# A change to a kernel

A Trainium2 kernel in Tile for eight cores. Each change is traced through the code before it is run; then its result is given, and at the end why.

## The inputs

From the reference program:

~~~python
kernel_name = 'mk_vit_tower_postln_d1_tok_img768_r4_ef3a3f'
~~~

The reference program's inputs, by name, type and shape, before any split over the cores:

~~~text
x: bfloat16 [32, 3, 64, 64]
L0_tok_W: bfloat16 [192, 768]
L0_tok_b: bfloat16 [192]
L0_attn_in_proj_w: bfloat16 [4, 768, 192]
L0_attn_conv_w: bfloat16 [4, 384, 4]
L0_attn_conv_b: bfloat16 [4, 384]
L0_attn_x_proj_w: bfloat16 [4, 44, 384]
L0_attn_dt_proj_w: bfloat16 [4, 384, 12]
L0_attn_dt_proj_b: bfloat16 [4, 384]
L0_attn_A_log: bfloat16 [4, 384, 16]
L0_attn_D_param: bfloat16 [4, 384]
L0_attn_out_proj_w: bfloat16 [4, 192, 384]
L0_attn_ln_g: bfloat16 [4, 192]
L0_attn_ln_b: bfloat16 [4, 192]
L0_ffn_Wr: bfloat16 [8, 192]
L0_ffn_Wi: bfloat16 [8, 768, 192]
L0_ffn_bi: bfloat16 [8, 768]
L0_ffn_Wo: bfloat16 [8, 192, 768]
L0_ffn_bo: bfloat16 [8, 192]
~~~

## The kernel

This version passes the check below. Lines that stand in the diff are not repeated here, as marked.

~~~python
import concourse.bass as bass
import concourse.tile as tile
from concourse import mybir
BF = mybir.dt.bfloat16
F32 = mybir.dt.float32
ACT = mybir.ActivationFunctionType
ALU = mybir.AluOpType
PSUM = bass.MemoryType.PSUM
L = 4
DM = 192
DI = 384
NST = 16
R = 12
NTOK = 64
NH = 2
TT = NTOK // NH
NS = TT // 16
GROUPS = [list(range(8))]
def input_shard_spec():
    ax = ("core_a", "core_b", "hbm")
    return {
        "x": (ax, None, None, None),
        "L0_ffn_Wi": (ax, None, None),
        "L0_ffn_bi": (ax, None),
        "L0_ffn_Wo": (ax, None, None),
    }
def kernel(tc, ins, outs):
    nc = tc.nc
    V, S, G, T = nc.vector, nc.scalar, nc.gpsimd, nc.tensor
    act = S.activation
    ins = {k: v[tuple(slice(None) for _ in v.shape)] for k, v in ins.items()}
    outs = [o[tuple(slice(None) for _ in o.shape)] for o in outs]
# ... lines 33 to 39 stand in the diff
        outw = const.tile([96, 2, DI], BF, name="outw")
# ... lines 41 to 54 stand in the diff
        bo = const.tile([8, DM], BF, name="bo")
# ... lines 56 to 101 stand in the diff
        V.memset(eps[:], 1e-5)
        xpad, dA, dblS = [], [], []
        for h in range(NH):
            xp_ = const.tile([128, 3, NS, 19], BF, name=f"xpad{h}")
            V.memset(xp_[:], 0.0)
            xpad.append(xp_)
            da_ = const.tile([128, 3, NST, NS, 16], F32, name=f"dA{h}")
            G.memset(da_[:, :, :, :, 0], 0.0)
            dA.append(da_)
# ... lines 111 to 134 stand in the diff
            psB = mctx.enter_context(tc.tile_pool(name="psB", bufs=2, space=PSUM))
            xacc, pm_, py_ = [], [], []
            for h in range(NH):
                t = psX.tile([128, 512], F32, name=f"xacc{h}")
                T.matmul(t[:], lhsT=zrow[:, 0:128], rhs=zrow[:], start=True, stop=True, skip_group_check=True)
                xacc.append(t)
                pm_.append(psX.tile([128, 512], F32, name=f"pm{h}"))
                py_.append(psX.tile([128, 512], F32, name=f"py{h}"))
# ... lines 143 to 376 stand in the diff
                mv = work.tile([NTOK, 3], F32, name="mv", tag="mv")
                V.bn_stats(st[:], src)
                V.bn_aggr(mv[:, 0:2], st[:])
                act(mv[:, 2:3], mv[:, 1:2], ACT.Ln, bias=eps[0:NTOK])
                act(mv[:, 2:3], mv[:, 2:3], ACT.Exp, scale=-0.5)
                V.tensor_scalar(out=dst, in0=src, scalar1=mv[:, 0:1], scalar2=mv[:, 2:3], op0=ALU.subtract, op1=ALU.mult)
            layernorm(h_sb[:], tacc)
        with ExitStack() as fctx:
            psM = fctx.enter_context(tc.tile_pool(name="psM", bufs=3, space=PSUM))
            psN = fctx.enter_context(tc.tile_pool(name="psN", bufs=1, space=PSUM))
            psQ = fctx.enter_context(tc.tile_pool(name="psQ", bufs=2, space=PSUM))
            pt = psQ.tile([96, 2, NTOK], F32, name="Q", tag="Q")
            for c in range(2):
                T.transpose(pt[:, c, :], h_sb[:, c * 96:(c + 1) * 96], identf[0:NTOK, 0:NTOK])
            hsend = const.tile([97, 2, NTOK], BF, name="hsend")
            V.memset(hsend[96:97], 1.0)
            hTf = const.tile([96, 2, NTOK], F32, name="hTf")
            V.tensor_copy(hsend[0:96], pt[:])
            S.copy(hTf[:], pt[:])
            hall = const.tile([97, 8, 2, NTOK], BF, name="hall")
            with tc.collective(replica_groups=GROUPS, shared_outs=[hall[:]], sems=1) as cc:
                (recv,) = cc.sems
                inc = cc.remote_dma_broadcast_einops(hall[:], hsend[:], remote_sem=recv, repeat="R p c t -> S p R c t")
                cc.wait_inc(recv, inc, acquire=[hall[:]])
            pl = psQ.tile([NTOK, 8], F32, name="Q", tag="Q")
            for c in range(2):
                T.matmul(pl[:], lhsT=hTf[:, c, :], rhs=wrT[:, c, :], start=c == 0, stop=c == 1)
            lg = const.tile([NTOK, 8], F32, name="lg")
            mx = const.tile([NTOK, 8], F32, name="mx")
            sm2 = const.tile([NTOK, 4], F32, name="sm2")
            ex = const.tile([NTOK, 8], F32, name="ex")
            wgt = const.tile([NTOK, 8], BF, name="wgt")
            V.tensor_copy(lg[:], pl[:])
            V.max(mx[:], lg[:])
            V.tensor_scalar(out=sm2[:, 0:1], in0=mx[:, 0:1], scalar1=-1.0, scalar2=None, op0=ALU.mult)
            act(ex[:], lg[:], ACT.Exp, bias=sm2[:, 0:1])
            act(sm2[:, 1:2], mx[:, 1:2], ACT.Exp, bias=sm2[:, 0:1])
            act(sm2[:, 2:3], sm2[:, 1:2], ACT.Ln, bias=1.0)
            act(sm2[:, 3:4], sm2[:, 2:3], ACT.Exp, scale=-1.0)
            V.scalar_tensor_tensor(out=ex[:], in0=lg[:], scalar=mx[:, 1:2], in1=ex[:], op0=ALU.is_ge, op1=ALU.mult)
            V.tensor_scalar(out=wgt[:], in0=ex[:], scalar1=sm2[:, 3:4], scalar2=None, op0=ALU.mult)
            pw = psQ.tile([8, NTOK], BF, name="Q", tag="Q")
            T.transpose(pw[:], wgt[:], ident[0:NTOK, 0:NTOK])
            wT = const.tile([8, NTOK], BF, name="wT")
            V.tensor_copy(wT[:], pw[:])
            pwb = psQ.tile([96, 8, NTOK], F32, name="Q", tag="Q")
            for e in range(8):
                T.matmul(pwb[:, e, :], lhsT=ident[0:8, e:e + 1].to_broadcast([8, 96]), rhs=wT[:], start=True, stop=True)
            wb = const.tile([96, 8, NTOK], BF, name="wb")
            V.tensor_copy(wb[:], pwb[:])
            S.preload_act_table_set("gelu_and_others")
            ff = const.tile([128, 6, 512], BF, name="ff")
            pn = psN.tile([96, 2, 512], F32, name="N", tag="N")
            for f in range(6):
                pm = psM.tile([128, 512], F32, name="M", tag="M")
                for c in range(2):
                    kk = 97 if c == 0 else 96
                    T.matmul(pm[:].rearrange("p (r t) -> p r t", r=8), lhsT=wiT[0:kk, c, f * 128:(f + 1) * 128], rhs=hall[0:kk, :, c, :], start=c == 0, stop=c == 1)
                act(ff[:, f, :], pm[:], ACT.Gelu)
            for f in range(6):
                for o in range(2):
                    T.matmul(pn[:, o, :], lhsT=woT[:, f, o * 96:(o + 1) * 96], rhs=ff[:, f, :], start=f == 0, stop=f == 5)
            S.preload_act_table_set("natural_log_exp_and_others")
            part = const.tile([96, 2, 512], BF, name="part")
            V.tensor_copy(part[:, 0, :], pn[:, 0, :])
            S.copy(part[:, 1, :], pn[:, 1, :])
            got = const.tile([96, 8, 2, NTOK], BF, name="got")
            with tc.collective(replica_groups=GROUPS, shared_outs=[got[:]], sems=1) as cc:
                (recv,) = cc.sems
                inc = cc.remote_dma_broadcast_einops(got[:], part[:], remote_sem=recv, rearrange="R p c (S t) -> S p R c t")
                cc.wait_inc(recv, inc, acquire=[got[:]])
            prod = const.tile([96, 8, 2, NTOK], BF, name="prod")
            V.tensor_tensor(out=prod[:], in0=got[:], in1=wb[:].unsqueeze(2).to_broadcast([96, 8, 2, NTOK]), op=ALU.mult)
            pf = psQ.tile([NTOK, DM], F32, name="Q", tag="Q")
            T.matmul(pf[:], lhsT=wT[:], rhs=bo[:], start=True, stop=False, skip_group_check=True)
            for r in range(8):
                for c in range(2):
                    T.matmul(pf[:, c * 96:(c + 1) * 96], lhsT=prod[:, r, c, :], rhs=ident[0:96, 0:96], start=False, stop=r == 7, skip_group_check=True)
            v = const.tile([NTOK, DM], F32, name="v")
            V.tensor_tensor(out=v[:], in0=pf[:], in1=h_sb[:], op=ALU.add)
            res = const.tile([NTOK, DM], BF, name="res")
            layernorm(res[:], v[:])
            every = const.tile([NTOK, 8, DM], BF, name="every")
            with tc.collective(replica_groups=GROUPS, shared_outs=[every[:]], sems=1) as cc:
                (recv,) = cc.sems
                inc = cc.remote_dma_broadcast_einops(every[:], res[:], remote_sem=recv, repeat="R p f -> S p R f")
                cc.wait_inc(recv, inc, acquire=[every[:]])
            nc.sync.dma_start(out=outs[0].rearrange("(r b) t f -> (b t) r f", r=8), in_=every[:])
~~~

## The check

Each version is built for the chip and then run in the instruction-level simulator with its race detector on. The run must end, and the outputs must be finite and agree with the reference within bounds. A version can fail by a data race, a semaphore race, a deadlock, NaN or inf, wrong values, a read of memory that it has not written, or a refusal by the build. The simulator fills memory that was never written with NaN and refuses most reads of bytes that still belong to an earlier tile. Tile gives a tile its slot at its first write; tiles of one tag take their slots in the order in which the code first writes them, while other ready work may be reordered; a deadlock over slots is found when the kernel is built. The race detector takes semaphore waits and drains, with what follows from them, as order. Queue order serves between TensorE's matmuls and transposes, except in the row-tile case below; on another engine it does not order a compute instruction's write after an earlier compute instruction's read, whatever the distance. It also counts as data races, when nothing orders them, two engines on one PSUM bank and 32-partition quadrant, reads included; two matmuls from different row tiles of one tiling mode into one bank and quadrant; and two Pool instructions in which different Q7 cores both read or both write the same 16 partitions, the cores being counted from each operand's start partition. A wait on an engine's compute instruction covers its earlier compute instructions. Most reads of SBUF or PSUM bytes last written under another tensor's name are refused, padding included.

## Change 1, to the kernel above

~~~diff
--- before.py
+++ after.py
@@ -33,7 +33,6 @@
     from contextlib import ExitStack
     with ExitStack() as ctx:
         const = ctx.enter_context(tc.tile_pool(name="const", bufs=1))
-        S.preload_act_table_set("natural_log_exp_and_others")
         xr = const.tile([16, 3, 1024], BF, name="xr")
         tokw = const.tile([96, 2, 768], BF, name="tokw")
         inw = const.tile([128, 6, DM], BF, name="inw")
@@ -41,14 +40,14 @@
         convw = const.tile([128, L, 3, 4], BF, name="convw")
         xpw = const.tile([44, L, DI], BF, name="xpw")
         dtw = const.tile([128, L, 3, R], BF, name="dtw")
-        dtwT = const.tile([64, L, 3, 128], BF, name="dtwT")
+        dtb = const.tile([128, L, 3], BF, name="dtb")
         alog = const.tile([128, L, 3, NST], BF, name="alog")
         dpar = const.tile([128, L, 3], BF, name="dpar")
         lng = const.tile([TT, L, DM], BF, name="lng")
         rows = const.tile([1, L * DI + L * DM + DM], BF, name="rows")
         o_cb, o_lb, o_tb = 0, L * DI, L * DI + L * DM
         my_in = const.tile([128, 3, DM], BF, name="my_in")
-        my_out = const.tile([96, DI], BF, name="my_out")
+        my_out = const.tile([96, 2, DI], BF, name="my_out")
         wi = const.tile([128, 6, DM], BF, name="wi")
         wo = const.tile([96, 2, 768], BF, name="wo")
         wr = const.tile([8, DM], BF, name="wr")
@@ -56,46 +55,48 @@
         wiT = const.tile([97, 2, 768], BF, name="wiT")
         def ld(out, in_, q=nc.sync):
             q.dma_start(out=out, in_=in_)
-        for b in range(4):
-            ld(xr[b * 4:(b + 1) * 4], ins["x"][b].rearrange("c (h y) w -> h c (y w)", y=16), (nc.sync, nc.scalar)[b % 2])
+        for c in range(3):
+            for b in range(4):
+                if c == 0:
+                    ld(xr[b * 4:(b + 1) * 4], ins["x"][b].rearrange("c (h y) w -> h c (y w)", y=16), (nc.sync, nc.scalar)[b % 2])
         ld(tokw[:], ins["L0_tok_W"].rearrange("(c p) f -> p c f", p=96))
-        ld(inw[:].rearrange("p (s c) h -> p s c h", s=2), ins["L0_attn_in_proj_w"][0].rearrange("(s p c) h -> p s c h", p=128, s=2))
-        ld(rows[:, o_tb:o_tb + DM], ins["L0_tok_b"].unsqueeze(0), nc.scalar)
-        ld(convw[:], ins["L0_attn_conv_w"].rearrange("l (p c) k -> p l c k", p=128), nc.scalar)
-        ld(outw[:], ins["L0_attn_out_proj_w"][0].rearrange("(c p) i -> p c i", p=96))
-        ld(rows[:, o_cb:o_cb + L * DI], ins["L0_attn_conv_b"].rearrange("l d -> (l d)").unsqueeze(0), nc.scalar)
+        ld(inw[:].rearrange("p (s c) h -> p s c h", s=2), ins["L0_attn_in_proj_w"][0].rearrange("(s p c) h -> p s c h", p=128, s=2), nc.scalar)
+        ld(convw[:], ins["L0_attn_conv_w"].rearrange("l (p c) k -> p l c k", p=128))
+        ld(rows[:, o_tb:o_tb + DM], ins["L0_tok_b"].unsqueeze(0))
         xps = ins["L0_attn_x_proj_w"].rearrange("l e i -> e l i")
-        ld(xpw[0:32], xps[12:44])
-        ld(xpw[32:44], xps[0:12])
+        ld(xpw[0:32], xps[12:44], nc.scalar)
+        ld(xpw[32:44], xps[0:12], nc.scalar)
+        ld(rows[:, o_cb:o_cb + L * DI], ins["L0_attn_conv_b"].rearrange("l d -> (l d)").unsqueeze(0))
         ld(dtw[:], ins["L0_attn_dt_proj_w"].rearrange("l (p c) r -> p l c r", p=128))
-        for l in range(L):
-            ld(dtwT[44:45, l], ins["L0_attn_dt_proj_b"][l].rearrange("(p c) -> c p", p=128).unsqueeze(0), (nc.sync, nc.scalar)[l % 2])
+        ld(dtb[:], ins["L0_attn_dt_proj_b"].rearrange("l (p c) -> p l c", p=128))
+        pid = nc.sync.partition_id()
+        ld(my_in[:], ins["L0_attn_in_proj_w"].rearrange("l (s p c) h -> (l s) p c h", p=128, s=2)[bass.ds(pid, 1)].rearrange("o p c h -> (o p) c h"))
         ld(alog[:], ins["L0_attn_A_log"].rearrange("l (p c) n -> p l c n", p=128))
         ld(dpar[:], ins["L0_attn_D_param"].rearrange("l (p c) -> p l c", p=128))
+        ld(outw[:], ins["L0_attn_out_proj_w"][0].rearrange("(c p) i -> p c i", p=96))
+        lay = nc.sync.snap(pid // 2) if hasattr(nc.sync, "snap") else pid // 2
+        ld(my_out[:], ins["L0_attn_out_proj_w"].rearrange("l (s p) i -> l p s i", p=96)[bass.ds(lay, 1)].rearrange("o p s i -> (o p) s i"))
         ld(rows[:, o_lb:o_lb + L * DM], ins["L0_attn_ln_b"].rearrange("l d -> (l d)").unsqueeze(0))
         ld(lng[:], ins["L0_attn_ln_g"].unsqueeze(0).to_broadcast([TT, L, DM]))
-        pid = nc.sync.partition_id()
-        ld(my_in[:], ins["L0_attn_in_proj_w"].rearrange("l (s p c) h -> (l s) p c h", p=128, s=2)[bass.ds(pid, 1)].rearrange("o p c h -> (o p) c h"))
-        ld(my_out[:], ins["L0_attn_out_proj_w"].rearrange("l (s p) i -> (l s) p i", p=96)[bass.ds(pid, 1)].rearrange("o p i -> (o p) i"))
         ld(wi[:], ins["L0_ffn_Wi"][0].rearrange("(p f) h -> p f h", p=128))
         ld(wo[:], ins["L0_ffn_Wo"][0].rearrange("(c p) f -> p c f", p=96))
         ld(wr[:], ins["L0_ffn_Wr"])
         ld(bo[:], ins["L0_ffn_bo"])
         ld(wiT[96:97, 0, :].rearrange("o (f p) -> o f p", f=6), ins["L0_ffn_bi"].rearrange("o (p f) -> o f p", p=128))
+        EN = mybir.EngineType
+        ctx.enter_context(tc.manual_schedule(engines={EN.PE, EN.Activation, EN.DVE, EN.Pool}))
+        S.preload_act_table_set("natural_log_exp_and_others")
         identf = const.tile([128, 128], F32, name="identf")
         ident = const.tile([128, 128], BF, name="ident")
         G.memset(identf[:], 0.0)
         G.affine_select(out=identf[:], in_=identf[:], compare_op=ALU.not_equal, fill=1.0, base=0,
                         pattern=[[-1, 128]], channel_multiplier=1)
-        V.tensor_copy(ident[:], identf[:])
+        zrow = const.tile([1, 512], BF, name="zrow")
+        V.memset(zrow[:], 0.0)
         ones = const.tile([1, NTOK], BF, name="ones")
         V.memset(ones[:], 1.0)
         twos = const.tile([1, NTOK], BF, name="twos")
         V.memset(twos[:], 2.0)
-        ones96 = const.tile([96, 1], BF, name="ones96")
-        V.memset(ones96[:], 1.0)
-        zrow = const.tile([1, 512], BF, name="zrow")
-        V.memset(zrow[:], 0.0)
         c40 = const.tile([128, 1], F32, name="c40")
         V.memset(c40[:], 40.0)
         eps = const.tile([128, 1], F32, name="eps")
@@ -111,24 +112,34 @@
             db_ = const.tile([64, TT], BF, name=f"dblS{h}")
             V.memset(db_[:], 1.0)
             dblS.append(db_)
+        V.tensor_copy(ident[:], identf[:])
+        sel = const.tile([32, NST], BF, name="sel")
+        V.tensor_tensor(out=sel[:], in0=ident[0:32, 0:16], in1=ident[0:32, 16:32], op=ALU.add)
+        sel2 = const.tile([32, 2, 128], BF, name="sel2")
+        selc = const.tile([32, 2], F32, name="selc")
+        V.reduce_sum(selc[:, 0:1], identf[0:32, 0:16], axis=mybir.AxisListType.X)
+        V.reduce_sum(selc[:, 1:2], identf[0:32, 16:32], axis=mybir.AxisListType.X)
+        V.tensor_copy(sel2[:], selc[:].unsqueeze(2).to_broadcast([32, 2, 128]))
         tokT = const.tile([128, 6, DM], BF, name="tokT")
         pT = const.tile([128, 6, NTOK], BF, name="pT")
         pT2 = const.tile([128, 6, NTOK], BF, name="pT2")
         inwT = const.tile([96, 2, 768], BF, name="inwT")
-        outwR = const.tile([128, 3, DM], BF, name="outwR")
-        outC = const.tile([128, L, 3, DM], BF, name="outC")
-        osum = const.tile([128, L, 3], F32, name="osum")
+        junk = const.tile([128, DM], BF, name="junk")
+        outC = const.tile([128, 3, DM], BF, name="outC")
         xpwT = const.tile([128, L, 3, 44], BF, name="xpwT")
-        diag = const.tile([128, L, 3, 4, 128], BF, name="diag")
-        convwf = const.tile([128, L, 3, 4], F32, name="convwf")
+        dtw13 = const.tile([128, L, 3, R + 1], BF, name="dtw13")
+        dtwT = const.tile([64, L, 3, 128], BF, name="dtwT")
+        diag = const.tile([128, L, 3, 5, 128], BF, name="diag")
+        convwf = const.tile([128, L, 3, 5], F32, name="convwf")
         eA = const.tile([128, L, 3, NST], F32, name="eA")
         woT = const.tile([128, 6, DM], BF, name="woT")
         wrT = const.tile([96, 2, 8], F32, name="wrT")
-        WSH = 2 * DI + 3 * 96 + 4
-        wsh = const.tile([128, WSH], BF, name="wsh")
-        wall = const.tile([128, 8, WSH], BF, name="wall")
-        G.memset(wsh[96:128, :], 0.0)
+        wshi = const.tile([96, 2 * DI], BF, name="wshi")
+        walli = const.tile([96, 8, 2 * DI], BF, name="walli")
+        wsho = const.tile([128, 3, DM], BF, name="wsho")
+        wallo = const.tile([128, 8, 3, DM], BF, name="wallo")
         work = ctx.enter_context(tc.tile_pool(name="work", bufs=2))
+        big = ctx.enter_context(tc.tile_pool(name="big", bufs=1))
         h_sb = const.tile([NTOK, DM], F32, name="h_sb")
         with ExitStack() as mctx:
             psX = mctx.enter_context(tc.tile_pool(name="psX", bufs=1, space=PSUM))
@@ -143,234 +154,305 @@
             TOK0 = 2 * TT
             xr2 = const.tile([16, 3, 4, 256], BF, name="xr2")
             for c in range(3):
-                cp = (V.tensor_copy, V.tensor_copy, S.copy)[c]
-                cp(xr2[:, c].rearrange("p w (y x) -> p w y x", y=16), xr[:, c, :].rearrange("p (y w x) -> p w y x", y=16, w=4))
+                V.tensor_copy(xr2[:, c].rearrange("p w (y x) -> p w y x", y=16), xr[:, c, :].rearrange("p (y w x) -> p w y x", y=16, w=4))
             pp = psB.tile([128, 6, NTOK], BF, name="B", tag="B")
             for c in range(3):
                 for yh in range(2):
                     for wx in range(4):
                         T.transpose(pp[:, c * 2 + yh, wx * 16:(wx + 1) * 16], xr2[:, c, wx, yh * 128:(yh + 1) * 128], ident[0:16, 0:16])
             ppv = pp[:].rearrange("p k (w t) -> p k t w", w=4)
-            V.tensor_copy(pT[:].rearrange("p k (t w) -> p k t w", w=4), ppv)
-            S.mul(pT2[:].rearrange("p k (t w) -> p k t w", w=4), ppv, 2.0)
             for k in range(6):
                 cc, yh = k // 2, k % 2
                 if k % 3 == 0:
-                    tw = psB.tile([128, 3, DM], BF, name="B", tag="B")
+                    tw = psB.tile([128, 3, DM], BF, name="B", tag="B") if k == 0 else py_[1][:, 0:288].bitcast(BF).rearrange("p (k d) -> p k d", k=3)
                 for e in range(2):
                     src = tokw[:, e, :].rearrange("p (y x c) -> p c y x", y=16, x=16)[:, cc, yh * 8:(yh + 1) * 8, :]
                     T.transpose(tw[:, k % 3, e * 96:(e + 1) * 96], src, ident[0:96, 0:96])
-                if k % 3 == 2:
-                    (V.tensor_copy if k == 2 else S.copy)(tokT[:, k - 2:k + 1, :], tw[:])
-            for h in range(NH):
+                if k == 2:
+                    S.copy(tokT[:, 0:3, :], tw[:])
+                    V.tensor_copy(pT[:].rearrange("p k (t w) -> p k t w", w=4), ppv)
+                if k == 5:
+                    V.tensor_copy(tokT[:, 3:6, :], tw)
+            S.mul(pT2[:].rearrange("p k (t w) -> p k t w", w=4), ppv, 2.0)
+            def embed(h):
                 ts_ = slice(h * TT, (h + 1) * TT)
                 for c in range(2):
                     dst = xacc[h][0:96, c * TT:(c + 1) * TT]
                     for k in range(6):
                         T.matmul(dst, lhsT=tokT[:, k, c * 96:(c + 1) * 96], rhs=pT[:, k, ts_], start=False, stop=False, skip_group_check=True)
                     T.matmul(dst, lhsT=rows[:, o_tb + c * 96:o_tb + (c + 1) * 96], rhs=ones[:, 0:TT], start=False, stop=True, skip_group_check=True)
-            for c in range(2):
-                t = psB.tile([96, 768], BF, name="B", tag="B")
-                for e in range(6):
-                    T.transpose(t[:, e * 128:(e + 1) * 128], inw[:, e, c * 96:(c + 1) * 96], ident[:])
-                (S.copy if c else V.tensor_copy)(inwT[:, c, :], t[:])
-            V.tensor_copy(convwf[:], convw[:])
-            for c in range(3):
-                for k in range(4):
-                    V.tensor_scalar(out=diag[:, 0, c, k, :], in0=ident[:], scalar1=convwf[:, 0, c, k:k + 1], scalar2=None, op0=ALU.mult)
-            t = psB.tile([128, L * 3, 44], BF, name="B", tag="B")
-            for l in range(L):
+            def prep_in0():
+                for c in range(2):
+                    t = psB.tile([96, 768], BF, name="B", tag="B")
+                    for e in range(6):
+                        T.transpose(t[:, e * 128:(e + 1) * 128], inw[:, e, c * 96:(c + 1) * 96], ident[:])
+                    if c:
+                        S.copy(inwT[:, c, :], t[:])
+                    else:
+                        V.tensor_copy(inwT[:, c, :], t[:])
+            def prep_conv0():
+                V.tensor_copy(convwf[:, :, :, 0:4], convw[:])
                 for c in range(3):
-                    T.transpose(t[:, l * 3 + c, :], xpw[:, l, :].rearrange("e (p c) -> e c p", c=3)[:, c, :], ident[0:44, 0:44])
-            V.tensor_copy(xpwT[:].rearrange("p l c e -> p (l c) e"), t[:])
-            V.tensor_scalar(out=eA[:], in0=alog[:], scalar1=80.0, scalar2=None, op0=ALU.min)
-            act(eA[:], eA[:], ACT.Exp)
-            for g in range(2):
+                    for k in range(4):
+                        V.tensor_scalar(out=diag[:, 0, c, k, :], in0=ident[:], scalar1=convwf[:, 0, c, k:k + 1], scalar2=None, op0=ALU.mult)
+            def prep_xp():
+                t = psB.tile([128, L * 3, 44], BF, name="B", tag="B")
+                for l in range(L):
+                    for c in range(3):
+                        T.transpose(t[:, l * 3 + c, :], xpw[:, l, :].rearrange("e (p c) -> e c p", c=3)[:, c, :], ident[0:44, 0:44])
+                S.copy(xpwT[:].rearrange("p l c e -> p (l c) e"), t[:])
+            def prep_dt(g):
+                if g == 0:
+                    G.tensor_copy(dtw13[:, :, :, 0:R], dtw[:])
+                    G.tensor_copy(dtw13[:, :, :, R], dtb[:])
                 t = psB.tile([64, 2, 3, 128], BF, name="B", tag="B")
                 for l in range(2):
                     for c in range(3):
-                        T.transpose(t[32:44, l, c, :], dtw[:, g * 2 + l, c, :], ident[:])
-                (S.copy if g else V.tensor_copy)(dtwT[32:44, g * 2:g * 2 + 2], t[32:44])
-            def center(l, src):
-                G.tensor_tensor(out=outC[:, l].rearrange("p c (s o) -> p s c o", s=2)[:, 0], in0=src(0), in1=osum[:, l, :].unsqueeze(2).to_broadcast([128, 3, 96]), op=ALU.subtract)
-                G.tensor_tensor(out=outC[:, l].rearrange("p c (s o) -> p s c o", s=2)[:, 1], in0=src(1), in1=osum[:, l, :].unsqueeze(2).to_broadcast([128, 3, 96]), op=ALU.subtract)
-            def prep_out0():
+                        T.transpose(t[32:45, l, c, :], dtw13[:, g * 2 + l, c, :], ident[:])
+                V.tensor_copy(dtwT[32:45, g * 2:g * 2 + 2], t[32:45])
+            def prep_A():
+                V.tensor_scalar(out=eA[:], in0=alog[:], scalar1=80.0, scalar2=None, op0=ALU.min)
+                act(eA[:], eA[:], ACT.Exp)
+                V.tensor_copy(convwf[:, :, :, 4], dpar[:])
+                for c in range(3):
+                    V.tensor_scalar(out=diag[:, 0, c, 4, :], in0=ident[:], scalar1=convwf[:, 0, c, 4:5], scalar2=None, op0=ALU.mult)
+            def prep_diag(l, c):
+                G.tensor_tensor(out=diag[:, l, c], in0=ident[:].unsqueeze(1).to_broadcast([128, 5, 128]),
+                                in1=convwf[:, l, c, :].unsqueeze(2).to_broadcast([128, 5, 128]), op=ALU.mult)
+            def prep_out(dst, src):
                 t = psB.tile([128, 3, DM], BF, name="B", tag="B")
                 for c in range(3):
                     for o in range(2):
-                        T.transpose(t[:, c, o * 96:(o + 1) * 96], outw[:, o, :].rearrange("e (p c) -> e c p", c=3)[:, c, :], ident[0:96, 0:96])
+                        T.transpose(t[:, c, o * 96:(o + 1) * 96], src[:, o, :].rearrange("e (p c) -> e c p", c=3)[:, c, :], ident[0:96, 0:96])
+                mn = work.tile([128, 3], F32, name="mn", tag="mn")
                 for c in range(3):
-                    act(outwR[:, c, :], t[:, c, :], ACT.Copy, accum_out=osum[:, 0, c:c + 1])
-                G.tensor_scalar(out=osum[:, 0, :], in0=osum[:, 0, :], scalar1=1.0 / DM, scalar2=0.0, op0=ALU.mult, op1=ALU.add)
-                center(0, lambda s: outwR[:, :, s * 96:(s + 1) * 96])
-            def prep_shard():
+                    act(junk[:], t[:, c, :], ACT.Copy, scale=1.0 / DM, accum_out=mn[:, c:c + 1])
+                for c in range(3):
+                    V.tensor_scalar(out=dst[:, c, :], in0=t[:, c, :], scalar1=mn[:, c:c + 1], scalar2=None, op0=ALU.subtract)
+            def prep_in_shard():
                 for c in range(2):
                     t = psB.tile([96, DI], BF, name="B", tag="B")
                     for e in range(3):
                         T.transpose(t[:, e * 128:(e + 1) * 128], my_in[:, e, c * 96:(c + 1) * 96], ident[:])
-                    (S.copy if c else V.tensor_copy)(wsh[0:96, c * DI:(c + 1) * DI], t[:])
-                t = psB.tile([128, 3, 96], BF, name="B", tag="B")
-                for c in range(3):
-                    T.transpose(t[:, c, :], my_out[:].rearrange("e (p c) -> e c p", c=3)[:, c, :], ident[0:96, 0:96])
-                V.tensor_copy(wsh[:, 2 * DI:2 * DI + 288].rearrange("p (c o) -> p c o", c=3), t[:])
-                t = psB.tile([128, 4], F32, name="B", tag="B")
-                T.matmul(t[:, 3:4], lhsT=zrow[:, 0:128], rhs=zrow[:, 0:1], start=True, stop=True)
-                for c in range(3):
-                    T.matmul(t[:, c:c + 1], lhsT=my_out[:].rearrange("e (p c) -> e c p", c=3)[:, c, :], rhs=ones96[:], start=True, stop=True)
-                V.tensor_copy(wsh[:, 2 * DI + 288:], t[:])
-                with tc.collective(replica_groups=GROUPS, shared_outs=[wall[:]], sems=1) as cc:
-                    (recv,) = cc.sems
-                    inc = cc.remote_dma_broadcast_einops(wall[:], wsh[:], remote_sem=recv, repeat="R p f -> S p R f")
-                    cc.wait_inc(recv, inc, acquire=[wall[:]])
-            def prep_layer(l):
-                for c in range(3):
-                    G.tensor_tensor(out=diag[:, l, c], in0=ident[:].unsqueeze(1).to_broadcast([128, 4, 128]),
-                                    in1=convwf[:, l, c, :].unsqueeze(2).to_broadcast([128, 4, 128]), op=ALU.mult)
-                so = 2 * DI + 288
-                G.tensor_tensor(out=osum[:, l, :], in0=wall[:, 2 * l, so:so + 3], in1=wall[:, 2 * l + 1, so:so + 3], op=ALU.add)
-                G.tensor_scalar(out=osum[:, l, :], in0=osum[:, l, :], scalar1=1.0 / DM, scalar2=0.0, op0=ALU.mult, op1=ALU.add)
-                center(l, lambda s: wall[:, 2 * l + s, 2 * DI:so].rearrange("p (c o) -> p c o", c=3))
+                    V.tensor_copy(wshi[:, c * DI:(c + 1) * DI], t[:])
+            cx = ExitStack()
+            ccs = {}
+            def send_in():
+                ccs["cc"] = cc = cx.enter_context(tc.collective(replica_groups=GROUPS, shared_outs=[walli[:], wallo[:]], sems=2))
+                ccs["inc"] = cc.remote_dma_broadcast_einops(walli[:], wshi[:], remote_sem=cc.sems[0], repeat="R p f -> S p R f")
+            def send_out():
+                cc = ccs["cc"]
+                ccs["inco"] = cc.remote_dma_broadcast_einops(wallo[:], wsho[:], remote_sem=cc.sems[1], repeat="R p c f -> S p R c f")
+            def wait_in():
+                ccs["cc"].wait_inc(ccs["cc"].sems[0], ccs["inc"], acquire=[walli[:]])
+            def wait_out():
+                ccs["cc"].wait_inc(ccs["cc"].sems[1], ccs["inco"], acquire=[wallo[:]])
+                cx.close()
             def w_in(l, s, c, e):
                 if l == 0:
                     return inwT[:, c, s * DI + e * 128:s * DI + (e + 1) * 128]
-                return wall[0:96, 2 * l + s, c * DI + e * 128:c * DI + (e + 1) * 128]
+                return walli[0:96, 2 * l + s, c * DI + e * 128:c * DI + (e + 1) * 128]
+            def w_out(l, c):
+                return outC[:, c, :] if l == 0 else wallo[:, 2 * l, c, :]
             def layer(l, h):
                 pm, pyo = pm_[h], py_[h]
                 seq = lambda a: a.rearrange("p e (s t) -> p e s t", s=NS)
-                p_xi = pm[:, 0:3 * TT].rearrange("p (e t) -> p e t", e=3)
-                p_cv = pm[:, 3 * TT:6 * TT].rearrange("p (e t) -> p e t", e=3)
-                p_z = pm[:, 6 * TT:9 * TT].rearrange("p (e t) -> p e t", e=3)
-                p_dt = pm[:, 9 * TT:12 * TT].rearrange("p (e t) -> p e t", e=3)
+                blk = lambda i: pm[:, i * 3 * TT:(i + 1) * 3 * TT].rearrange("p (e t) -> p e t", e=3)
+                p_xi, p_cv, p_z, p_dt = blk(0), blk(1), blk(2), blk(3)
                 p_db = pm[0:44, 12 * TT:13 * TT]
                 p_y = pyo[:, 0:3 * TT].rearrange("p (e t) -> p e t", e=3)
                 p_o = pyo[0:TT, 3 * TT:3 * TT + DM]
-                xT = work.tile([96, 2, TT], BF, name="xT", tag=f"xT{h}")
-                S.copy(xT[:].rearrange("p c t -> p (c t)"), xacc[h][0:96, 0:2 * TT])
-                for e in range(3):
-                    for c in range(2):
-                        T.matmul(p_xi[:, e, :], lhsT=w_in(l, 0, c, e), rhs=xT[:, c, :], start=c == 0, stop=c == 1)
-                S.copy(xpad[h][:, :, :, 3:19], seq(p_xi))
-                for c in range(3):
-                    for k in range(4):
-                        T.matmul(p_cv[:, c, :].rearrange("p (s t) -> p s t", s=NS), lhsT=diag[:, l, c, k, :], rhs=xpad[h][:, c, :, k:k + 16], start=k == 0, stop=False)
-                    T.matmul(p_cv[:, c, :], lhsT=rows[:, o_cb + l * DI:o_cb + (l + 1) * DI].rearrange("o (p c) -> o c p", c=3)[:, c, :], rhs=ones[:, 0:TT], start=False, stop=True)
-                def silu(dst, src, tag):
-                    sg = work.tile([128, 3, TT], F32, name="sg" + tag, tag=f"sg{tag}{h}")
-                    act(sg[:], src, ACT.Relu, bias=c40[:])
-                    act(sg[:], sg[:], ACT.Exp, bias=c40[:], scale=-1.0)
-                    act(sg[:], sg[:], ACT.Ln, bias=1.0)
-                    act(sg[:], sg[:], ACT.Exp, scale=-1.0)
-                    V.tensor_tensor(out=dst, in0=src, in1=sg[:], op=ALU.mult)
-                xc = work.tile([128, 3, TT], BF, name="xc", tag=f"xc{h}")
-                silu(xc[:], p_cv, "x")
-                for c in range(3):
-                    T.matmul(p_db, lhsT=xpwT[:, l, c, :], rhs=xc[:, c, :], start=c == 0, stop=c == 2)
-                S.copy(dblS[h][0:44, :], p_db)
-                for c in range(3):
-                    T.matmul(p_dt[:, c, :], lhsT=dtwT[32:45, l, c, :], rhs=dblS[h][32:45, :], start=True, stop=True)
-                sa = work.tile([128, 3, TT], F32, name="sa", tag=f"sa{h}")
-                act(sa[:], p_dt, ACT.Abs)
-                act(sa[:], sa[:], ACT.Exp, scale=-1.0)
-                sl = work.tile([128, 3, TT], F32, name="sl", tag=f"sl{h}")
-                act(sl[:], sa[:], ACT.Ln, bias=1.0)
-                su = work.tile([128, 3, TT], F32, name="su", tag=f"su{h}")
-                V.tensor_scalar(out=su[:], in0=sa[:], scalar1=1.0, scalar2=1.0, op0=ALU.add, op1=ALU.subtract)
-                sm = work.tile([128, 3, TT], F32, name="sm", tag=f"sm{h}")
-                V.scalar_tensor_tensor(out=sm[:], in0=p_dt, scalar=0.0, in1=sa[:], op0=ALU.max, op1=ALU.add)
-                V.tensor_tensor(out=sl[:], in0=sl[:], in1=su[:], op=ALU.subtract)
-                dt = work.tile([128, 3, TT], F32, name="dt", tag=f"dt{h}")
-                V.scalar_tensor_tensor(out=dt[:], in0=sl[:], scalar=0.0, in1=sm[:], op0=ALU.min, op1=ALU.add)
-                bc = work.tile([128, 2, NST, TT], BF, name="bc", tag=f"bc{h}")
+                W = lambda shape, dt_, nm: (big if nm in ("E", "bc", "dtA", "dBu", "hs") else work).tile(shape, dt_, name=nm, tag=f"{nm}{h}")
+                xT = W([96, 2, TT], BF, "xT")
+                sgx, sgz = W([128, 3, TT], F32, "sgx"), W([128, 3, TT], F32, "sgz")
+                xc, zs, sz, yz, u = (W([128, 3, TT], BF, n) for n in ("xc", "zs", "sz", "yz", "u"))
+                sa, sl, su, sm, sr, dt = (W([128, 3, TT], F32, n) for n in ("sa", "sl", "su", "sm", "sr", "dt"))
+                E = W([32, NST, TT], BF, "E")
+                bc = W([128, 2, NST, TT], BF, "bc")
+                dtA = W([128, 3, NST, NS, 15], F32, "dtA")
+                dBu, hs = W([128, 3, NST, TT], BF, "dBu"), W([128, 3, NST, TT], BF, "hs")
+                sq, ss, zt = W([TT, DM], F32, "sq"), W([TT, 2], F32, "ss"), W([TT, DM], BF, "zt")
+                pb = {}
+                def proj(s, dst):
+                    for e in range(3):
+                        for c in range(2):
+                            T.matmul(dst[:, e, :], lhsT=w_in(l, s, c, e), rhs=xT[:, c, :], start=c == 0, stop=c == 1)
+                def conv():
+                    for c in range(3):
+                        for k in range(4):
+                            T.matmul(seq(p_cv)[:, c], lhsT=diag[:, l, c, k, :], rhs=xpad[h][:, c, :, k:k + 16], start=k == 0, stop=False)
+                        T.matmul(p_cv[:, c, :], lhsT=rows[:, o_cb + l * DI:o_cb + (l + 1) * DI].rearrange("o (p c) -> o c p", c=3)[:, c, :], rhs=ones[:, 0:TT], start=False, stop=True)
+                def xproj():
+                    for c in range(3):
+                        T.matmul(p_db, lhsT=xpwT[:, l, c, :], rhs=xc[:, c, :], start=c == 0, stop=c == 2)
+                def dtproj():
+                    for c in range(3):
+                        T.matmul(p_dt[:, c, :], lhsT=dtwT[32:45, l, c, :], rhs=dblS[h][32:45, :], start=True, stop=True)
                 def expand(j):
-                    pb = psB.tile([128, NST, TT], F32, name="B", tag="B")
-                    for n in range(NST):
-                        T.matmul(pb[:, n, :], lhsT=ident[0:32, j * NST + n:j * NST + n + 1].to_broadcast([32, 128]), rhs=dblS[h][0:32, :], start=True, stop=True)
-                    S.copy(bc[:, j], pb[:])
-                expand(0)
-                dtA = work.tile([128, 3, NST, NS, 15], F32, name="dtA", tag="dtA")
-                dtv = seq(dt[:])
-                u = work.tile([128, 3, TT], BF, name="u", tag=f"u{h}")
-                for c in range(3):
-                    (V if c == 0 else G).tensor_tensor(
-                        out=dtA[:, c], in0=dtv[:, c, :, 1:16].unsqueeze(1).to_broadcast([128, NST, NS, 15]),
+                    pb[j] = psB.tile([128, NST, TT], F32, name="B", tag="B")
+                    T.matmul(pb[j][:], lhsT=sel2[:, j, :], rhs=E[:], start=True, stop=True)
+                def mk_dtA(c, eng):
+                    eng.tensor_tensor(
+                        out=dtA[:, c], in0=seq(dt[:])[:, c, :, 1:16].unsqueeze(1).to_broadcast([128, NST, NS, 15]),
                         in1=eA[:, l, c, :].unsqueeze(2).unsqueeze(3).to_broadcast([128, NST, NS, 15]), op=ALU.mult)
+                def mk_dA(c):
                     act(dA[h][:, c, :, :, 1:16], dtA[:, c], ACT.Exp, scale=-1.0)
-                    if c == 0:
-                        V.tensor_tensor(out=u[:], in0=dt[:], in1=xc[:], op=ALU.mult)
-                expand(1)
-                dBu = work.tile([128, 3, NST, TT], BF, name="dBu", tag=f"dBu{h}")
-                hs = work.tile([128, 3, NST, TT], BF, name="hs", tag=f"hs{h}")
-                xcD = work.tile([128, 3, TT], BF, name="xcD", tag=f"xcD{h}")
-                G.tensor_tensor(out=xcD[:], in0=xc[:], in1=dpar[:, l, :].unsqueeze(2).to_broadcast([128, 3, TT]), op=ALU.mult)
-                T.matmul(p_y, lhsT=ident[:], rhs=xcD[:], start=True, stop=False, skip_group_check=True)
-                for c in range(3):
+                def mk_dBu(c):
                     V.tensor_tensor(out=dBu[:, c], in0=u[:, c].unsqueeze(1).to_broadcast([128, NST, TT]), in1=bc[:, 0], op=ALU.mult)
-                for c in range(3):
+                def scan(c):
                     V.tensor_tensor_scan(out=hs[:, c].rearrange("p n t -> p (n t)"),
                                          data0=dA[h][:, c].rearrange("p n s t -> p (n s t)"),
                                          data1=dBu[:, c].rearrange("p n t -> p (n t)"),
                                          initial=0.0, op0=ALU.mult, op1=ALU.add)
-                    (G if c < 2 else V).tensor_tensor(out=dBu[:, c], in0=hs[:, c], in1=bc[:, 1], op=ALU.mult)
-                    for n in range(NST):
-                        T.matmul(p_y[:, c, :], lhsT=ident[:], rhs=dBu[:, c, n, :], start=False, stop=n == NST - 1, skip_group_check=True)
-                for e in range(3):
-                    for c in range(2):
-                        T.matmul(p_z[:, e, :], lhsT=w_in(l, 1, c, e), rhs=xT[:, c, :], start=c == 0, stop=c == 1)
-                sz = work.tile([128, 3, TT], BF, name="sz", tag=f"sz{h}")
-                silu(sz[:], p_z, "z")
-                yz = work.tile([128, 3, TT], BF, name="yz", tag=f"yz{h}")
-                V.tensor_tensor(out=yz[:], in0=p_y, in1=sz[:], op=ALU.mult)
-                for c in range(3):
-                    T.matmul(p_o, lhsT=yz[:, c, :], rhs=outC[:, l, c, :], start=c == 0, stop=c == 2, skip_group_check=True)
-                sq = work.tile([TT, DM], F32, name="sq", tag=f"sq{h}")
-                ss = work.tile([TT, 2], F32, name="ss", tag=f"ss{h}")
-                act(sq[:], p_o, ACT.Square, accum_out=ss[:, 0:1])
-                act(ss[:, 1:2], ss[:, 0:1], ACT.Ln, bias=eps[0:TT], scale=1.0 / DM)
-                act(ss[:, 1:2], ss[:, 1:2], ACT.Exp, scale=-0.5)
-                zt = work.tile([TT, DM], BF, name="zt", tag=f"zt{h}")
-                V.scalar_tensor_tensor(out=zt[:], in0=p_o, scalar=ss[:, 1:2], in1=lng[:, l, :], op0=ALU.mult, op1=ALU.mult)
-                lb = o_lb + l * DM
-                if l < L - 1:
-                    for c in range(2):
-                        dst = xacc[h][0:96, c * TT:(c + 1) * TT]
-                        T.matmul(dst, lhsT=rows[:, lb + c * 96:lb + (c + 1) * 96], rhs=ones[:, 0:TT], start=False, stop=False, skip_group_check=True)
-                        T.matmul(dst, lhsT=zt[:, c * 96:(c + 1) * 96], rhs=ident[0:TT, 0:TT], start=False, stop=True, skip_group_check=True)
-                dst = xacc[0][h * TT:(h + 1) * TT, TOK0:TOK0 + DM]
-                T.matmul(dst, lhsT=ident[0:TT, 0:TT], rhs=zt[:], start=False, stop=True, skip_group_check=True)
-            def prep_tok():
+                def hC(c, eng):
+                    eng.tensor_tensor(out=dBu[:, c], in0=hs[:, c], in1=bc[:, 1], op=ALU.mult)
+                def skip_D():
+                    for c in range(3):
+                        T.matmul(p_y[:, c, :], lhsT=diag[:, l, c, 4, :], rhs=xc[:, c, :], start=c == 0, stop=False, skip_group_check=True)
+                def ysum(c0, c1, n0, n1):
+                    for n in range(n0, n1):
+                        T.matmul(p_y[:, c0:c1, :], lhsT=ident[:], rhs=dBu[:, c0:c1, n, :], start=False, stop=n == NST - 1, skip_group_check=True)
+                def oproj():
+                    for c in range(3):
+                        T.matmul(p_o, lhsT=yz[:, c, :], rhs=w_out(l, c), start=c == 0, stop=c == 2, skip_group_check=True)
+                def resid():
+                    lb = o_lb + l * DM
+                    if l < L - 1:
+                        for c in range(2):
+                            dst = xacc[h][0:96, c * TT:(c + 1) * TT]
+                            T.matmul(dst, lhsT=zt[:, c * 96:(c + 1) * 96], rhs=ident[0:TT, 0:TT], start=False, stop=True, skip_group_check=True)
+                    dst = xacc[0][h * TT:(h + 1) * TT, TOK0:TOK0 + DM]
+                    T.matmul(dst, lhsT=ident[0:TT, 0:TT], rhs=zt[:], start=False, stop=True, skip_group_check=True)
+                def resid_b():
+                    lb = o_lb + l * DM
+                    if l < L - 1:
+                        for c in range(2):
+                            dst = xacc[h][0:96, c * TT:(c + 1) * TT]
+                            T.matmul(dst, lhsT=rows[:, lb + c * 96:lb + (c + 1) * 96], rhs=ones[:, 0:TT], start=False, stop=False, skip_group_check=True)
+                E40 = 2.3538526683702e17
+                stt = V.scalar_tensor_tensor
+                return [
+                    (0.0, lambda: S.copy(xT[:].rearrange("p c t -> p (c t)"), xacc[h][0:96, 0:2 * TT])),
+                    (0.35, lambda: proj(0, p_xi)),
+                    (0.75, lambda: S.copy(xpad[h][:, :, :, 3:19], seq(p_xi))),
+                    (0.8, lambda: proj(1, p_z)),
+                    (1.1, conv),
+                    (1.15, resid_b),
+                    (2.1, lambda: act(sgx[:], p_cv, ACT.Relu, bias=c40[:])),
+                    (2.4, lambda: act(sgx[:], sgx[:], ACT.Exp, scale=-1.0)),
+                    (2.65, lambda: act(sgx[:], sgx[:], ACT.Ln, bias=1.0, scale=E40)),
+                    (2.95, lambda: act(sgx[:], sgx[:], ACT.Exp, scale=-1.0)),
+                    (3.3, lambda: V.tensor_tensor(out=xc[:], in0=p_cv, in1=sgx[:], op=ALU.mult)),
+                    (3.35, lambda: act(sgz[:], p_z, ACT.Relu, bias=c40[:])),
+                    (3.6, lambda: act(sgz[:], sgz[:], ACT.Exp, scale=-1.0)),
+                    (3.7, xproj),
+                    (4.0, lambda: S.copy(dblS[h][0:44, :], p_db)),
+                    (4.1, lambda: act(sgz[:], sgz[:], ACT.Ln, bias=1.0, scale=E40)),
+                    (4.2, lambda: G.tensor_tensor(out=E[:], in0=dblS[h][0:32, :].unsqueeze(1).to_broadcast([32, NST, TT]), in1=sel[:].unsqueeze(2).to_broadcast([32, NST, TT]), op=ALU.mult)),
+                    (4.3, dtproj),
+                    (4.35, lambda: act(sgz[:], sgz[:], ACT.Exp, scale=-1.0)),
+                    (4.6, lambda: act(sa[:], p_dt, ACT.Abs)),
+                    (4.9, lambda: act(sa[:], sa[:], ACT.Exp, scale=-1.0)),
+                    (5.15, lambda: act(sl[:], sa[:], ACT.Ln, bias=1.0)),
+                    (5.15, lambda: V.tensor_scalar(out=su[:], in0=sa[:], scalar1=1.0, scalar2=1.0, op0=ALU.add, op1=ALU.subtract)),
+                    (5.2, lambda: S.copy(zs[:], p_z)),
+                    (5.3, lambda: stt(out=sm[:], in0=p_dt, scalar=0.0, in1=sa[:], op0=ALU.max, op1=ALU.add)),
+                    (5.35, lambda: G.tensor_tensor(out=sz[:], in0=zs[:], in1=sgz[:], op=ALU.mult)),
+                    (5.4, lambda: expand(0)),
+                    (5.5, lambda: V.tensor_tensor(out=sr[:], in0=sm[:], in1=su[:], op=ALU.subtract)),
+                    (5.7, lambda: V.tensor_tensor(out=dt[:], in0=sl[:], in1=sr[:], op=ALU.add)),
+                    (5.85, lambda: expand(1)),
+                    (5.85, lambda: S.copy(bc[:, 0], pb[0][:])),
+                    (5.9, lambda: mk_dtA(0, V)),
+                    (5.9, lambda: mk_dtA(1, G)),
+                    (6.5, lambda: V.tensor_tensor(out=u[:], in0=dt[:], in1=xc[:], op=ALU.mult)),
+                    (6.5, lambda: mk_dA(0)),
+                    (6.7, lambda: mk_dBu(0)),
+                    (6.85, lambda: mk_dtA(2, G)),
+                    (7.0, lambda: mk_dA(1)),
+                    (7.05, lambda: scan(0)),
+                    (7.45, lambda: S.copy(bc[:, 1], pb[1][:])),
+                    (7.95, lambda: mk_dA(2)),
+                    (8.2, lambda: mk_dBu(1)),
+                    (8.2, lambda: hC(0, G)),
+                    (8.5, lambda: scan(1)),
+                    (9.0, skip_D),
+                    (9.6, lambda: mk_dBu(2)),
+                    (9.65, lambda: hC(1, G)),
+                    (9.95, lambda: scan(2)),
+                    (10.85, lambda: ysum(0, 2, 0, 8)),
+                    (11.1, lambda: hC(2, V)),
+                    (11.3, lambda: ysum(0, 2, 8, 16)),
+                    (11.6, lambda: ysum(2, 3, 0, 8)),
+                    (12.0, lambda: ysum(2, 3, 8, 16)),
+                    (12.4, lambda: V.tensor_tensor(out=yz[:], in0=p_y, in1=sz[:], op=ALU.mult)),
+                    (12.7, oproj),
+                    (13.2, lambda: act(sq[:], p_o, ACT.Square, accum_out=ss[:, 0:1])),
+                    (13.5, lambda: act(ss[:, 1:2], ss[:, 0:1], ACT.Ln, bias=eps[0:TT], scale=1.0 / DM)),
+                    (13.75, lambda: act(ss[:, 1:2], ss[:, 1:2], ACT.Exp, scale=-0.5)),
+                    (14.0, lambda: stt(out=zt[:], in0=p_o, scalar=ss[:, 1:2], in1=lng[:, l, :], op0=ALU.mult, op1=ALU.mult)),
+                    (14.4, resid),
+                ]
+            def prep_tok(part):
                 tok_dst = xacc[0][0:NTOK, TOK0:TOK0 + DM]
-                for k in range(6):
-                    T.matmul(tok_dst, lhsT=pT2[:, k, :], rhs=tokT[:, k, :], start=False, stop=False, skip_group_check=True)
+                if part < 2:
+                    for k in range(part * 3, part * 3 + 3):
+                        T.matmul(tok_dst, lhsT=pT2[:, k, :], rhs=tokT[:, k, :], start=False, stop=False, skip_group_check=True)
+                    return
                 T.matmul(tok_dst, lhsT=twos[:], rhs=rows[:, o_tb:o_tb + DM], start=False, stop=False, skip_group_check=True)
                 for l in range(L):
                     T.matmul(tok_dst, lhsT=ones[:], rhs=rows[:, o_lb + l * DM:o_lb + (l + 1) * DM], start=False, stop=l == L - 1, skip_group_check=True)
-            def prep_ffn():
-                for c in range(2):
-                    t = psB.tile([96, 768], BF, name="B", tag="B")
-                    for f in range(6):
-                        T.transpose(t[:, f * 128:(f + 1) * 128], wi[:, f, c * 96:(c + 1) * 96], ident[:])
-                    S.copy(wiT[0:96, c, :], t[:])
-                for g in range(2):
-                    t = psB.tile([128, 3, DM], BF, name="B", tag="B")
-                    for f in range(3):
-                        for o in range(2):
-                            T.transpose(t[:, f, o * 96:(o + 1) * 96], wo[:, o, :].rearrange("e (p f) -> e f p", f=6)[:, g * 3 + f, :], ident[0:96, 0:96])
-                    S.copy(woT[:, g * 3:g * 3 + 3, :], t[:])
+            def prep_wi(c):
+                t = psB.tile([96, 768], BF, name="B", tag="B")
+                for f in range(6):
+                    T.transpose(t[:, f * 128:(f + 1) * 128], wi[:, f, c * 96:(c + 1) * 96], ident[:])
+                S.copy(wiT[0:96, c, :], t[:])
+            def prep_wo(g):
+                t = psB.tile([128, 3, DM], BF, name="B", tag="B")
+                for f in range(3):
+                    for o in range(2):
+                        T.transpose(t[:, f, o * 96:(o + 1) * 96], wo[:, o, :].rearrange("e (p f) -> e f p", f=6)[:, g * 3 + f, :], ident[0:96, 0:96])
+                S.copy(woT[:, g * 3:g * 3 + 3, :], t[:])
+            def prep_wr():
                 t = psB.tile([96, 2, 8], BF, name="B", tag="B")
                 for c in range(2):
                     T.transpose(t[:, c, :], wr[:, c * 96:(c + 1) * 96], ident[0:8, 0:8])
                 S.copy(wrT[:], t[:])
-            prep_out0()
-            prep_shard()
-            layer(0, 0)
-            prep_tok()
-            layer(0, 1)
+            P = 7.5
+            prog = [
+                (-2.0, lambda: embed(0)),
+                (-1.5, prep_in0),
+                (-1.4, lambda: embed(1)),
+                (-1.0, prep_conv0),
+                (0.9, prep_xp),
+                (1.2, lambda: prep_dt(0)),
+                (3.36, prep_A),
+                (2.2, lambda: prep_dt(1)),
+                (2.5, prep_in_shard),
+                (5.0, send_in),
+                (8.0, lambda: prep_out(outC, outw)),
+                (9.6, lambda: prep_out(wsho, my_out)),
+                (10.5, send_out),
+                (2 * P - 0.1, wait_in),
+                (2 * P + 9.7, wait_out),
+                (2 * P + 2.2, lambda: prep_tok(0)),
+                (3 * P + 2.2, lambda: prep_tok(1)),
+                (4 * P + 2.2, lambda: prep_tok(2)),
+                (4 * P + 2.7, lambda: prep_wi(0)),
+                (5 * P + 2.2, lambda: prep_wi(1)),
+                (5 * P + 2.5, prep_wr),
+                (6 * P + 2.2, lambda: prep_wo(0)),
+                (7 * P + 2.2, lambda: prep_wo(1)),
+            ]
             for l in range(1, L):
-                prep_layer(l)
-                if l == 2:
-                    prep_ffn()
+                for c in range(3):
+                    prog.append((3.9 + l * 0.01, lambda l=l, c=c: prep_diag(l, c)))
+            for l in range(L):
                 for h in range(NH):
-                    layer(l, h)
+                    prog += [((2 * l + h) * P + t, f) for t, f in layer(l, h)]
+            prog.sort(key=lambda e: e[0])
+            for _, f in prog:
+                f()
             tacc = xacc[0][0:NTOK, TOK0:TOK0 + DM]
             def layernorm(dst, src):
                 st = work.tile([NTOK, 6], F32, name="st", tag="st")
~~~

### Trace

1. The hunks in order.
- Constants: `dtb` added, `dtwT` moved, `my_out` becomes [96,2,DI], first table preload moves down.
- Loads: queues reshuffled. `dtb` replaces the row DMAs into `dtwT[44:45]`. `my_out` is indexed by `lay = pid // 2`.
- `tc.manual_schedule` for PE, Activation, DVE and Pool. `ones96` removed.
- `sel`, `sel2`, `selc`, `dtw13`, `junk`, `walli`/`wallo`, `wshi`/`wsho` added. `diag` gets a fifth tap. Pool `big` (bufs=1) added.
- Second `tw` moves into `py_[1]`. Prep becomes closures. One collective with two semaphores stays open.
- `layer` returns timed closures. `prog` sorts them with period P = 7.5.

2. Loads. Does every byte have a writer? `xr` is loaded only when c == 0, by four DMAs that each carry all three channels, so all 16 partitions are filled. `dtb` covers [128,4,3]. `my_out` takes layer `lay` as p, s, i: 96 x 2 x 384, all written. pid 0..7 gives lay 0..3, inside L = 4.

3. `dtwT` row 44. `G.tensor_copy(dtw13[:, :, :, R], dtb[:])` fills column 12, and the transpose into `t[32:45]` puts it on partition 44. `V.tensor_copy(dtwT[32:45, ...], t[32:45])` moves 13 rows, and `dtproj` reads 32:45 against `dblS` row 44, memset to 1.0 and never overwritten by the 0:44 copy. Written and correct.

4. `expand` as one matmul. `sel[k,n]` is 1 for n = k mod 16. `selc[:,0]` is 1 for k < 16, `selc[:,1]` for 16..31. E[k,n,t] = dbl[k,t]·sel[k,n], so `pb[j]` = dbl[16j+n,t]: k=0 gives B0, k=17 gives C1. Output is 16·32 = 512 fp32, one 2 KiB bank. The value matches the old sixteen matmuls.

5. Slots under fixed order. Could a psB tile (bufs=2) be needed before a reader that is emitted later? `pp` takes one slot and the first `tw` the other; the second `tw` is 288 fp32 = 576 bf16 = 3·192 in `py_[1]`. The copies and `S.mul(pT2...)` precede `prep_in0`. Per layer, pb[0] is written at 5.4 and pb[1] at 5.85. The stable sort keeps `expand(1)` before `S.copy(bc[:, 0], pb[0][:])`, and pb[1] is read at 7.45. Modulo 7.5 the other psB users sit at 0.5 and 2.1 (`prep_out`), 2.2, 2.5 and 2.7, or before the first expand: -1.5, 0.9, 1.2, 2.2, 2.5. None falls in 5.4..7.45, so no third tile waits on a later reader. The final trip, 7P+2.2, also lies outside.

6. Single-buffer `big` tags. `layer(l,h)` calls tile() for all layers before any write, but a slot is taken at first write. E is written at 4.2 and last read at 5.85; bc spans 5.85..11.1; dBu 6.7..12.0; the same h returns 15 later. Layer 1, h=0 writes dBu at 21.7, after 12.0. No cycle over slots.

7. Written-bits. `skip_D` uses start only at c == 0. That clears the whole `py_` bank, so c=1 and c=2 find clear bits and overwrite, then `ysum` adds; this is the first-flag-once idiom that the Trainium skill's PSUM page describes. `oproj` starts at 12.7, after `yz` read p_y at 12.4, and the next `skip_D` for that h is at 24. In `pm`, each projection and conv group finishes before another start. `xacc` keeps the initial zero matmul and start=False throughout.

8. Row tiles. `dtproj` uses row tile 32 and the conv bias matmul row tile 0, both into `pm`. Between them lies the chain p_cv → sgx → xc → p_db → `dblS`, across ScalarE and VectorE with waits; the next conv follows the layer's own chain. Ordered.

9. Engine legality. Pool operands include `dtw13`, `E`, `sz`, `dtA`, `dBu`, `diag`; these and the others are all SBUF, starting at partition 0. VectorE pairs have at most one PSUM input. `sz` reads `zs`, the SBUF copy of p_z, so Pool never touches PSUM.

10. First reads of prep. `convwf[...,4]` and eA are written at 3.36; `prep_diag` reads at 3.91, `mk_dtA` at 5.9. xpwT 0.9 before 3.7, outC 8.0 before 12.7, wshi 2.5 before 5.0, wsho 9.6 before 10.5. `junk` is only written.

11. Arithmetic. exp(-relu(x+40))·e^40 + 1 equals the old 1 + exp(40 - relu). dt = sl + (max(x,0) + sa - su) is the old sum with the clamp omitted, a rounding-level change. `prep_out` accumulates t/DM over all 192 columns and subtracts it, so both output halves are centred together. Biases: `resid_b` at 1.15 follows the xT copy at 0.0, and `resid` at 14.4 precedes the next copy at 15.0.

12. Collective. Two sends use separate semaphores, sems[0] and sems[1]. `wait_in` at 14.9 precedes the first `walli` read, layer 1's `proj` at 15.35. `wait_out` at 24.7 precedes `oproj` of layer 1 at 27.7. Both sends precede both waits on every core, so no cross-core cycle. Core 2l sends the layer-l output weights and `w_out` reads slot 2l; `walli` slot 2l+s matches `(l s)`. How the builder treats a context held open over other work is not in the printed lines.

13. Space. `wall` (16960 B) and `wsh` give way to 12288 + 9216 + 1536 + 1152, `outC` shrinks by 3456 and `diag` grows by 3072. The layer tiles in `big` fall from about 44 KB to about 30 KB, so the net is a reduction. In the FFN part the fixed order is safe: psQ, psM and psN tiles are each read before the slot is needed again.

14. Weighing. No fault follows from the printed lines. The riskiest new access is PE reading `wallo` after a collective left open across a layer, closed by `wait_inc(ccs["cc"].sems[1], ..., acquire=[wallo[:]])` ahead of `oproj`. The forecast is a pass, with residual doubt over the open collective and builder rules.

Verdict before the run: it passes the check (chance of passing: 77 in 100).

### Result

The version passed the check.

## Why change 1 passed

A near version failed with a data race:

~~~text
concourse.bass_interp.WorkerRaceCondition: Worker process crashed during simulation: 1 (exit code 1), 2 (exit code 1), 3 (exit code 1), 4 (exit code 1), 5 (exit code 1), 6 (exit code 1), 8 (exit code 1)
Worker 1 raised bass_rust.RaceCondition: Multi-core race on wallo_199: prior op issued by core 2, current op issued by core 0 (detected on core 0)
READ(wallo_199) without proper synchronization with prior op WRITE(wallo_199) that updates collective_1_88 to 8, but this READ only waited on collective_1_88 >= 0.
[cut]
~~~

From that version to this one:

~~~diff
--- before.py
+++ after.py
@@ -435,5 +435,5 @@
                 (10.5, send_out),
                 (2 * P - 0.1, wait_in),
-                (4 * P + 3.0, wait_out),
+                (2 * P + 9.7, wait_out),
                 (2 * P + 2.2, lambda: prep_tok(0)),
                 (3 * P + 2.2, lambda: prep_tok(1)),
~~~

The near version broke at the output-weight exchange, `wallo`. By the settled multi-core facts, `wait_inc` executes nothing by default. This core's reads and writes of the `acquire=` buffers wait for the count only if they come later in program order. What matters is therefore where `wait_out` sorts in `prog`.

With P = 7.5, `(2 * P + 9.7, wait_out)` sits at 24.7. The first `wallo` read is layer 1's `oproj` for h = 0, at 2P + 12.7 = 27.7. Layer 0 reads `outC` instead, so every `wallo` read follows the declaration.

In the near version `(4 * P + 3.0, wait_out)` sits at 33.0, after that read but before h = 1's at 35.2. The message fits: core 0's READ of `wallo_199` "only waited on collective_1_88 >= 0", so no count was attached. The prior write was core 2's. Layer 1 reads `wallo[:, 2 * l, c, :]`, slot 2, which core 2 fills. The message names no instruction, but the h = 0 `oproj` is the only `wallo` read that sorts ahead of 33.0.

The rule comes from the settled facts; the sort keys come from the code, and the message agrees. `walli` is kept the same way: `wait_in` at 14.9 precedes layer 1's `proj` at 15.35. A chip was not run.

The trace in hindsight. The forecast was right. Step 12 decided it: it recomputed `wait_out` at 24.7 against layer 1's `oproj` at 27.7 and matched `w_out`'s slot 2l to the sending core. Step 14 then named the `wallo` read as the riskiest access and `wait_inc` with `acquire=[wallo[:]]` as the line that closes it, which the near version's failure confirms. The recounts hold, among them 16960 B for `wall`, 12288 and 9216 B for its successors, and about 44 KB against about 30 KB for the layer tiles. Step 12 left open how the builder treats a collective held open over other work; the pass settles that for this kernel's build and simulation.

To carry over. When a change turns straight-line code into closures sorted by a time key, compute the key of each `wait_inc` and of the first read of its acquired buffer. The declaration guards only reads and writes issued after it.
